# A change to a kernel

A Trainium2 kernel in Tile for eight cores. Each change is traced through the code before it is run; then its result is given, and at the end why.

## The inputs

From the reference program:

~~~python
kernel_name = 'mk_decoder_preln_d1_seqx_r8_2707fd'
~~~

The reference program's inputs, by name, type and shape, before any split over the cores:

~~~text
x: bfloat16 [16, 128, 256]
fside_S2_0: bfloat16 [128]
ctx_2048: bfloat16 [16, 128, 256]
L0_attn_W_Q: bfloat16 [16, 256, 128]
L0_attn_b_Q: bfloat16 [16, 128]
L0_attn_W_K: bfloat16 [16, 256, 128]
L0_attn_b_K: bfloat16 [16, 128]
L0_attn_W_V: bfloat16 [16, 256, 128]
L0_attn_b_V: bfloat16 [16, 128]
L0_attn_W_O: bfloat16 [16, 128, 256]
L0_attn_b_O: bfloat16 [256]
L0_xattn_k: bfloat16 [16, 256]
L0_ffn_gate_w: bfloat16 [16, 256]
L0_ffn_expert_gate_up: bfloat16 [16, 352, 256]
L0_ffn_expert_down: bfloat16 [16, 256, 176]
L0_ffn_shared_gate_up: bfloat16 [1408, 256]
L0_ffn_shared_down: bfloat16 [256, 704]
L0_ffn_shared_gate_vec: bfloat16 [1, 256]
~~~

## The kernel

This version passes the check below.

~~~python
from contextlib import ExitStack
import ml_dtypes
import numpy as np
import concourse.bass as bass
from concourse import mybir
BF = mybir.dt.bfloat16
F32 = mybir.dt.float32
ACT = mybir.ActivationFunctionType
ALU = mybir.AluOpType
AX = mybir.AxisListType
BFN = ml_dtypes.bfloat16
AXES = ("core_a", "core_b", "hbm")
EPS = 1e-5
GROUP = [list(range(8))]
def input_shard_spec():
    return {
        "x": (AXES, None, None),
        "ctx_2048": (AXES, None, None),
        "L0_ffn_expert_gate_up": (AXES, None, None),
        "L0_ffn_shared_gate_up": (AXES, None),
        "L0_ffn_expert_down": (None, AXES, None),
        "L0_ffn_shared_down": (AXES, None),
    }
def _tables():
    f = np.arange(64)
    inv = 1.0 / 10000.0 ** (2 * f / 128.0)
    ang = np.outer(inv, np.arange(128))
    s0 = 128.0 ** -0.25
    cos, sin = np.tile(np.cos(ang) * s0, (2, 2)), np.tile(np.sin(ang) * s0, (2, 2))
    rope = np.concatenate([cos, sin, -sin, cos], 1)
    ident = np.eye(128)
    q = np.arange(128) % 64
    mask_a = np.where(np.arange(64)[None, :] <= q[:, None], 0.0, -1e30)
    mask_b = np.where(np.arange(128)[None, :] <= 64 + q[:, None], 0.0, -1e30)
    bd = np.kron(np.eye(16), np.ones((8, 8)))
    z = np.zeros((128, 184))
    for b in range(2):
        for j in range(8):
            z[b * 64 + j * 8:b * 64 + j * 8 + 8, 56 + b * 64 + j] = 1.0
    const = np.concatenate([ident, mask_a, mask_b, bd, z, rope], 1)
    ex = np.kron(np.eye(16), np.ones((1, 8)))
    return const.astype(BFN), ex.astype(BFN)
def kernel(tc, ins, outs):
    nc = tc.nc
    out = outs[0]
    x, ctxi, fside = ins["x"], ins["ctx_2048"], ins["fside_S2_0"]
    WQ, WK, WV, WO = (ins["L0_attn_W_" + s] for s in "QKVO")
    bQ, bK, bV, bO = (ins["L0_attn_b_" + s] for s in "QKVO")
    kx = ins["L0_xattn_k"]
    gw, egu, edn = ins["L0_ffn_gate_w"], ins["L0_ffn_expert_gate_up"], ins["L0_ffn_expert_down"]
    sgu, sdn, svec = ins["L0_ffn_shared_gate_up"], ins["L0_ffn_shared_down"], ins["L0_ffn_shared_gate_vec"]
    const_np, ex_np = _tables()
    const_d = nc.inline_tensor(const_np, name="const_tab")
    exp_d = nc.inline_tensor(ex_np, name="exp_tab")
    kpad_d = nc.dram_tensor("kpad_d", [16, 384], BF)
    sy, pe, ve, sc, gp = nc.sync, nc.tensor, nc.vector, nc.scalar, nc.gpsimd
    with ExitStack() as es:
        P1 = es.enter_context(tc.tile_pool(name="p1", bufs=1))
        W = es.enter_context(tc.tile_pool(name="work", bufs=2))
        PS = es.enter_context(tc.tile_pool(name="ps", bufs=2, space=bass.MemoryType.PSUM))
        xnat = P1.tile([128, 2, 256], BF, name="xnat")
        sy.dma_start(out=xnat[:], in_=x[:, :, :].rearrange("b q c -> q b c"))
        NC = const_np.shape[1]
        const = P1.tile([128, 632], BF, name="const")
        sc.dma_start(out=const[:], in_=const_d[:, 0:632])
        ident = const[:, 0:128]
        mask_a = const[:, 128:192]
        mask_b = const[:, 192:320]
        bd = const[:, 320:448]
        zsel = const[:, 448:632]
        brow2 = P1.tile([8, 2, 256], BF, name="brow2")
        for i, bsrc in enumerate((bQ, bK)):
            sc.dma_start(out=brow2[:, i, :], in_=bsrc[:, :].rearrange("(a b) d -> a (b d)", b=2))
        kf = P1.tile([16, 256], BF, name="kf")
        sc.dma_start(out=kf[:], in_=kx[:, :])
        ropet = P1.tile([128, 1024], BF, name="ropet")
        sc.dma_start(out=ropet[:], in_=const_d[:, 632:1656])
        rope = ropet[:].rearrange("p (e c t) -> p e c t", e=2, c=2)
        gr = P1.tile([17, 256], BF, name="gr")
        sc.dma_start(out=gr[0:16, :], in_=gw[:, :])
        sc.dma_start(out=gr[16:17, :], in_=svec[:, :])
        expm = P1.tile([16, 128], BF, name="expm")
        sc.dma_start(out=expm[:], in_=exp_d[:, :])
        brow = P1.tile([16, 128], BF, name="brow")
        sc.dma_start(out=brow[:], in_=bV[:, :])
        wqk = [P1.tile([128, 2, 2, 4, 128], BF, name=f"wqk{g}", tag=f"wqk{g}") for g in range(4)]
        wq, wk = [w[:, 0] for w in wqk], [w[:, 1] for w in wqk]
        wv = [P1.tile([128, 4, 2, 128], BF, name=f"wv{g}") for g in range(4)]
        w1r = P1.tile([88, 8, 256], BF, name="w1r", tag="w1r")
        s1r = P1.tile([88, 2, 256], BF, name="s1r")
        def ldqk(dst, src, g):
            for k in range(2):
                sy.dma_start(out=dst[g][:, k],
                             in_=src[g * 4:(g + 1) * 4].rearrange("n (p k) d -> k p n d", k=2)[k])
        def ldv(g):
            sy.dma_start(out=wv[g][:].rearrange("p n k d -> p n (k d)"),
                         in_=WV[g * 4:(g + 1) * 4].rearrange("n (p k) d -> p n (k d)", k=2))
        for g in range(4):
            ldqk(wq, WQ, g)
            ldqk(wk, WK, g)
            if g == 0:
                bo_r = P1.tile([1, 256], BF, name="bo_r")
                sy.dma_start(out=bo_r[:], in_=bO[:].unsqueeze(0))
        ldv(0)
        ldv(1)
        ldv(2)
        ldv(3)
        w2sh = P1.tile([32, 3520], BF, name="w2sh", tag="x2e")
        sy.dma_start(out=w2sh[:, 0:2816].rearrange("p (e i) -> p e i", e=16), in_=edn[:, :, :].rearrange("e p i -> p e i"))
        sy.dma_start(out=w2sh[:, 2816:3520], in_=sdn[:, :])
        sy.dma_start(out=w1r[:], in_=egu[:, :, :].rearrange("e r c -> (e r) c").rearrange("(a p) c -> p a c", p=88))
        sy.dma_start(out=s1r[:], in_=sgu[:, :].rearrange("(a p) c -> p a c", p=88))
        cx = P1.tile([128, 2, 256], BF, name="cx")
        xres = P1.tile([128, 2, 256], BF, name="xres")
        for dst, src in ((cx, ctxi), (xres, x)):
            for b in range(2):
                sy.dma_start(out=dst[b * 64:(b + 1) * 64], in_=src[b].rearrange("(t q) c -> q t c", t=2))
        fs = P1.tile([128, 2], BF, name="fs")
        for b in range(2):
            sy.dma_start(out=fs[b * 64:(b + 1) * 64, :], in_=fside[:].rearrange("(t q) -> q t", t=2))
        wo = P1.tile([128, 16, 256], BF, name="wo")
        for h in range(2):
            sy.dma_start(out=wo[:, h * 8:(h + 1) * 8], in_=WO[h * 8:(h + 1) * 8].rearrange("n d m -> d n m"))
        ones = P1.tile([1, 256], BF, name="ones")
        ve.memset(ones[:], 1.0)
        mhalf = P1.tile([128, 1], F32, name="mhalf")
        gp.memset(mhalf[:], -0.5)
        def layernorm(src, dst):
            st = W.tile([128, 6], F32, tag="lnst", name="lnst")
            mv = W.tile([128, 2], F32, tag="lnmv", name="lnmv")
            ve.bn_stats(out=st[:], in_=src)
            ve.bn_aggr(out=mv[:], in_=st[:])
            r2 = W.tile([128, 1], F32, tag="lnr2", name="lnr2")
            ve.tensor_scalar(out=mv[:, 1:2], in0=mv[:, 1:2], scalar1=EPS, scalar2=None, op0=ALU.add)
            gp.tensor_tensor(out=r2[:], in0=mv[:, 1:2], in1=mhalf[:], op=ALU.pow)
            ve.tensor_scalar(out=dst, in0=src, scalar1=mv[:, 0:1], scalar2=r2[:, 0:1],
                             op0=ALU.subtract, op1=ALU.mult)
        def mtile(shape, tag="m", dt=F32):
            return PS.tile(shape, dt, tag=tag, name="ps_" + tag, bufs=1 if tag in ("tpa", "tph") else 2)
        bsb = P1.tile([128, 2, 2, 8], F32, name="bsb")
        bvT = P1.tile([128, 16], F32, name="bvT")
        ptb = mtile([128, 32], "tph", BF)
        for i in range(2):
            for eo in range(2):
                pe.transpose(ptb[:, (i * 2 + eo) * 8:(i * 2 + eo + 1) * 8], brow2[:, i, eo::2], ident[0:8, 0:8])
        ve.tensor_copy(out=bsb[:].rearrange("p a b c -> p (a b c)"), in_=ptb[:, 0:32])
        xnT = P1.tile([128, 2, 2, 128], BF, name="xnT")
        st0 = P1.tile([128, 2, 6], F32, name="st0")
        mv0 = P1.tile([128, 2, 2], F32, name="mv0")
        rs0 = P1.tile([128, 2], F32, name="rs0")
        for b in range(2):
            ve.bn_stats(out=st0[:, b, :], in_=xnat[:, b, :])
        for b in range(2):
            ve.bn_aggr(out=mv0[:, b, :], in_=st0[:, b, :])
        ve.tensor_scalar(out=rs0[:], in0=mv0[:, :, 1], scalar1=EPS, scalar2=None, op0=ALU.add)
        gp.tensor_tensor(out=rs0[:], in0=rs0[:], in1=mhalf[:].to_broadcast([128, 2]), op=ALU.pow)
        for b in range(2):
            xn = W.tile([128, 256], BF, tag="xn", name="xn")
            ve.tensor_scalar(out=xn[:], in0=xnat[:, b, :], scalar1=mv0[:, b, 0:1], scalar2=rs0[:, b:b + 1],
                             op0=ALU.subtract, op1=ALU.mult)
            pt = mtile([128, 2, 128], "tpa" if b else "tph", BF)
            for k in range(2):
                pe.transpose(pt[:, k, :], xn[:, k::2], ident)
            ve.tensor_copy(out=xnT[:, :, b, :], in_=pt[:])
        kz = P1.tile([16, 384], BF, name="kz")
        gp.memset(kz[:], 0.0)
        gp.tensor_copy(out=kz[:, 0:256], in_=kf[:, 255::-1])
        gp.dma_start(out=kpad_d[:, :], in_=kz[:])
        x1r = P1.tile([128, 16, 256], BF, name="x1r")
        for b in range(2):
            for j in range(8):
                p0 = b * 64 + j * 8
                sy.dma_start(out=x1r[p0:p0 + 8, :, :], in_=ctxi[b].rearrange("(h i) l -> i h l", i=8))
        tt = P1.tile([128, 16, 256], BF, name="tt")
        kb = kpad_d[:, :]
        for h in range(2):
            sy.dma_start(out=tt[:, h * 8:(h + 1) * 8],
                         in_=bass.AP(tensor=kb.tensor, offset=kb.offset + h * 8 * 384, ap=[[1, 128], [384, 8], [1, 256]]))
        qkr = P1.tile([128, 2, 8, 2, 256], BF, name="qkr")
        qr, kr = qkr[:, 0], qkr[:, 1]
        def proj_qk(pr):
            g, o = pr // 2, (pr % 2) * 2
            for i, wt in enumerate((wq, wk)):
                pq = mtile([128, 2, 256], "acc" if i else "m")
                for eo in range(2):
                    for k in range(2):
                        lw = wt[g][:, k].rearrange("p n d -> p (n d)")[:, o * 128 + eo:(o + 2) * 128:2]
                        pe.matmul(pq[:, eo, :], lhsT=lw, rhs=xnT[:, k].rearrange("p b q -> p (b q)"),
                                  start=(k == 0), stop=(k == 1))
                eo_s = W.tile([128, 2, 256], BF, tag="eo", bufs=3, name="eo")
                for eo in range(2):
                    sc.activation(out=eo_s[:, eo, :], in_=pq[:, eo, :], func=ACT.Identity,
                                  bias=bsb[:, i, eo, pr:pr + 1], scale=1.0)
                ab = W.tile([128, 2, 2, 256], BF, tag="ab", bufs=3, name="ab")
                ve.tensor_tensor(out=ab[:], in0=eo_s[:].unsqueeze(2).to_broadcast([128, 2, 2, 256]), in1=rope,
                                 op=ALU.mult)
                abf = ab[:].rearrange("p e c t -> p e (c t)")
                eng = gp if i == 1 else ve
                eng.tensor_tensor(out=qkr[:, i, pr].rearrange("p c t -> p (c t)"), in0=abf[:, 0], in1=abf[:, 1],
                                  op=ALU.add)
        def bv_ops():
            ptv = mtile([128, 16], "tph", BF)
            pe.transpose(ptv[:], brow[:], ident[0:16, 0:16])
            ve.tensor_copy(out=bvT[:], in_=ptv[:])
        vs = P1.tile([128, 2, 16, 128], BF, name="vs")
        def proj_v(g):
            for b in range(2):
                pv = mtile([128, 512], "acc" if b else "m")
                for k in range(2):
                    pe.matmul(pv[:], lhsT=xnT[:, k, b, :], rhs=wv[g][:, :, k, :], start=(k == 0), stop=(k == 1))
                (ve.tensor_copy if b else sc.copy)(out=vs[:, b, g * 4:(g + 1) * 4, :], in_=pv[:].rearrange("p (n d) -> p n d", n=4))
        mine_e = P1.tile([128, 4, 352], BF, name="mine_e")
        mine_s = P1.tile([128, 2, 176], BF, name="mine_s")
        w1e = P1.tile([128, 4, 8, 352], BF, name="w1e")
        w1s = P1.tile([128, 2, 1472], BF, name="w1s")
        mine_d = P1.tile([128, 28, 32], BF, name="mine_d")
        w2T = P1.tile([128, 8, 28, 32], BF, name="w2T")
        def shard_w():
            gp.memset(mine_d[64:128, 27, :], 0.0)
            ve.memset(w1s[:, :, 1408:1472], 0.0)
            for k in range(2):
                pt = mtile([128, 880], "acc", BF)
                for e in range(2):
                    for gu in range(2):
                        for h in range(2):
                            c0 = gu * 352 + e * 176 + h * 88
                            pe.transpose(pt[:, c0:c0 + 88], w1r[:, e * 4 + gu * 2 + h, k * 128:(k + 1) * 128],
                                         ident[0:88, 0:88])
                for h in range(2):
                    pe.transpose(pt[:, 704 + h * 88:792 + h * 88], s1r[:, h, k * 128:(k + 1) * 128],
                                 ident[0:88, 0:88])
                with tc.issue_after(last_pT[0].ins if hasattr(last_pT[0], "ins") else last_pT[0]):
                  ve.tensor_copy(out=mine_e[:, 2 * k:2 * k + 2, :], in_=pt[:, 0:704].rearrange("p (g f) -> p g f", g=2))
                ve.tensor_copy(out=mine_s[:, k, :], in_=pt[:, 704:880])
            pt = mtile([128, 28, 32], "acc", BF)
            for j in range(28):
                n = 64 if j == 27 else 128
                src = w2sh[:, j:2816:22] if j < 22 else w2sh[:, 2816 + (j - 22) * 128:2816 + (j - 22) * 128 + n]
                pe.transpose(pt[0:n, j, :], src, ident[0:32, 0:32])
            ve.tensor_copy(out=mine_d[:, 0:27, :], in_=pt[:, 0:27, :])
            ve.tensor_copy(out=mine_d[0:64, 27, :], in_=pt[0:64, 27, :])
            w1s_v = w1s[:, :, 0:1408].rearrange("p k (r f) -> p k r f", r=8)
            with tc.collective(replica_groups=GROUP, shared_outs=[w1e[:], w1s[:], w2T[:]], sems=3) as cc:
                r0, r1, r2 = cc.sems
                i0 = cc.remote_dma_broadcast_einops(w1e[:], mine_e[:], remote_sem=r0, repeat="R p a f -> S p a R f")
                i1 = cc.remote_dma_broadcast_einops(w1s_v, mine_s[:], remote_sem=r1, repeat="R p a f -> S p a R f")
                i2 = cc.remote_dma_broadcast_einops(w2T[:], mine_d[:], remote_sem=r2, repeat="R p a f -> S p R a f")
                cc.wait_inc(r0, i0, acquire=[w1e[:]])
                cc.wait_inc(r1, i1, acquire=[w1s[:]])
                cc.wait_inc(r2, i2, acquire=[w2T[:]])
        zT = P1.tile([128, 2, 16, 128], BF, name="zT")
        last_pn, last_pT = {}, {}
        def attn_group(t, par, prs):
            nh = len(prs)
            L = 64 * (t + 1)
            ps = mtile([128, nh, L], "s")
            mask = mask_a if t == 0 else mask_b
            pe.matmul(ps[:], lhsT=ident, rhs=mask.unsqueeze(1).to_broadcast([128, nh, L]), start=True, stop=False,
                      skip_group_check=True)
            sl = slice(par * 64, par * 64 + 64)
            for u, pr in enumerate(prs):
                for b in range(2):
                    for c in range(2):
                        q0 = b * 128 + t * 64
                        pe.matmul(ps[b * 64:(b + 1) * 64, u, :], lhsT=qr[sl, pr, c, q0:q0 + 64],
                                  rhs=kr[sl, pr, c, b * 128:b * 128 + L], start=False, stop=(c == 1),
                                  skip_group_check=True)
            nm = W.tile([128, 4], F32, tag="nm", name="nm")
            ve.tensor_reduce(out=nm[:], in_=ps[:], axis=AX.X, op=ALU.max, negate=True)
            p_s = W.tile([128, nh, L], BF, tag="p_s", name="p_s", bufs=2)
            rsum = W.tile([128, 4], F32, tag="rsum", name="rsum")
            for u in range(nh):
                sc.activation(out=p_s[:, u, :], in_=ps[:, u, :], func=ACT.Exp, bias=nm[:, u:u + 1], scale=1.0,
                              accum_out=rsum[:, u:u + 1])
            rinv = W.tile([128, 4], F32, tag="rinv", name="rinv")
            ve.reciprocal(out=rinv[:], in_=rsum[:])
            pn = W.tile([128, nh, L], BF, tag="pn", name="pn")
            last_pn[t] = gp.tensor_tensor(out=pn[:], in0=p_s[:], in1=rinv[:].unsqueeze(2).to_broadcast([128, nh, L]), op=ALU.mult)
            yield
            ptp = mtile([L, nh, 128], "tpa", BF)
            for u in range(nh):
                pe.transpose(ptp[:, u, :], pn[:, u, :], ident)
            pT = W.tile([128, 4, 128], BF, tag="pT", name="pT")
            last_pT[t] = ve.tensor_copy(out=pT[0:L], in_=ptp[:])
            pz = mtile([128, 4, 128], "m")
            for u in range(4):
                n = prs[u] * 2 + par
                for b in range(2):
                    bs = slice(b * 64, (b + 1) * 64)
                    pe.matmul(pz[:, u, bs], lhsT=vs[0:L, b, n, :], rhs=pT[0:L, u, bs], start=True, stop=True)
            n0 = prs[0] * 2 + par
            if t == 0 and n0 < 8:
                ve.tensor_tensor(out=zT[:, t, n0:n0 + 7:2, :], in0=pz[:],
                                 in1=bvT[:, n0:n0 + 7:2].unsqueeze(2).to_broadcast([128, 4, 128]), op=ALU.add)
            else:
                for u in range(4):
                    n = n0 + 2 * u
                    sc.activation(out=zT[:, t, n, :], in_=pz[:, u, :], func=ACT.Identity, bias=bvT[:, n:n + 1], scale=1.0)
            yield
        skx = P1.tile([128, 2, 256], BF, name="skx")
        x2T = P1.tile([128, 2, 2, 128], BF, name="x2T")
        x2e = P1.tile([128, 2, 2, 128, 8], BF, name="x2e", tag="x2e")
        def ctx_ops(t):
            ve.tensor_scalar(out=skx[:, t, :], in0=cx[:, t, :], scalar1=fs[:, t:t + 1], scalar2=None, op0=ALU.mult)
            pt = mtile([128, 2, 128], "tph", BF)
            for mb in range(2):
                pe.transpose(pt[:, mb, :], cx[:, t, mb * 128:(mb + 1) * 128], ident)
            for mb in range(2):
                ve.tensor_copy(out=x2T[:, t, mb, :].rearrange("p (h b j) -> p b h j", h=8, b=2),
                               in_=pt[:, mb].rearrange("p (b h j) -> p b h j", b=2, h=8))
        def expand_ops(t):
            with tc.issue_after(last_pn[t].ins if hasattr(last_pn[t], "ins") else last_pn[t]):
                for mb in range(2):
                    gp.tensor_copy(out=x2e[:, t, mb], in_=x2T[:, t, mb, :].unsqueeze(2).to_broadcast([128, 128, 8]))
        h1 = P1.tile([128, 2, 256], F32, name="h1")
        h2 = P1.tile([128, 2, 256], F32, name="h2")
        x3T = P1.tile([128, 2, 2, 128], BF, name="x3T")
        kv = P1.tile([128, 2, 16, 8, 8], BF, name="kv", tag="w1r")
        wmix = P1.tile([128, 2, 4, 128], BF, name="wmix")
        gT = P1.tile([128, 2, 17], BF, name="gT")
        vecb = P1.tile([128, 2, 128], BF, name="vecb")
        def gate_ops():
            pt = mtile([128, 2, 18], "tph", BF)
            for k in range(2):
                pe.transpose(pt[:, k, 0:17], gr[:, k * 128:(k + 1) * 128], ident[0:17, 0:17])
            ve.tensor_copy(out=gT[:], in_=pt[:, :, 0:17])
            ve.tensor_copy(out=vecb[:], in_=gT[:, :, 16:17].to_broadcast([128, 2, 128]))
        def hyena(t):
            po = mtile([128, 256], "acc")
            for i in range(16):
                n = (i // 8) * 8 + (i % 4) * 2 + (i // 4) % 2
                pe.matmul(po[:], lhsT=zT[:, t, n, :], rhs=wo[:, n, :], start=(i == 0), stop=False)
            pe.matmul(po[:], lhsT=ones[:, 0:128], rhs=bo_r[:], start=False, stop=True)
            ve.tensor_tensor(out=h1[:, t, :], in0=po[:], in1=xres[:, t, :], op=ALU.add)
            v = W.tile([128, 256], BF, tag="v", name="v")
            layernorm(h1[:, t, :], v[:])
            yield
            pt = mtile([128, 2, 128], "tph", BF)
            for mb in range(2):
                pe.transpose(pt[:, mb, :], v[:, mb * 128:(mb + 1) * 128], ident)
            vT = W.tile([128, 2, 128], BF, tag="vT", name="vT")
            for mb in range(2):
                sc.copy(out=vT[:, mb, :].rearrange("p (h b i) -> p b h i", h=8, b=2),
                        in_=pt[:, mb].rearrange("p (b h i) -> p b h i", b=2, h=8))
                ve.tensor_tensor(
                    out=kv[:, mb], in0=x2e[:, t, mb].rearrange("p (a j) i -> p a j i", j=8),
                    in1=vT[:, mb, :].rearrange("p (a i) -> p a i", i=8).unsqueeze(2).to_broadcast([128, 16, 8, 8]),
                    op=ALU.mult)
            sx = W.tile([128, 256], BF, tag="sx", name="sx")
            gp.tensor_tensor(out=sx[:], in0=v[:], in1=skx[:, t, :], op=ALU.mult)
            pd = mtile([128, 256], "tpa" if t else "m")
            pe.matmul(pd[:], lhsT=bd, rhs=sx[:], start=True, stop=True)
            skc = W.tile([128, 256], BF, tag="skc", name="skc")
            ve.tensor_tensor(out=skc[:], in0=pd[:], in1=cx[:, t, :], op=ALU.mult)
            yield
            pacc = mtile([128, 256], "acc")
            kvv = kv[:].rearrange("p m (h b) j i -> p m h (b j i)", b=2)
            for hh in range(4):
                py = mtile([128, 2, 256], ("acc" if hh % 2 else "tpa") if t else "m")
                for u in range(2):
                    h = hh * 2 + u
                    hg = t * 8 + h
                    pe.matmul(py[:, u, :], lhsT=kvv[:, 0, h, :], rhs=tt[:, hg, 255::-1], start=True, stop=False)
                    pe.matmul(py[:, u, 128:256], lhsT=kvv[:, 1, h, :], rhs=tt[:, hg, 255:127:-1], start=False,
                              stop=True)
                yx = W.tile([128, 2, 256], BF, tag="yx", name="yx")
                ve.tensor_tensor(out=yx[:], in0=py[:], in1=x1r[:, t * 8 + hh * 2:t * 8 + hh * 2 + 2, :], op=ALU.mult)
                for u in range(2):
                    h = hh * 2 + u
                    pe.matmul(pacc[:], lhsT=zsel[:, 56 - 8 * h:184 - 8 * h], rhs=yx[:, u, :], start=(h == 0),
                              stop=False)
                yield
            pe.matmul(pacc[:], lhsT=ident, rhs=skc[:], start=False, stop=True)
            ve.tensor_tensor(out=h2[:, t, :], in0=pacc[:], in1=h1[:, t, :], op=ALU.add)
            x3 = W.tile([128, 256], BF, tag="x3", name="x3")
            layernorm(h2[:, t, :], x3[:])
            pt = mtile([128, 2, 128], "tph", BF)
            for k in range(2):
                pe.transpose(pt[:, k, :], x3[:, k * 128:(k + 1) * 128], ident)
            ve.tensor_copy(out=x3T[:, t], in_=pt[:])
            yield
            pl = mtile([128, 16], "tpa")
            for k in range(2):
                pe.matmul(pl[:], lhsT=x3T[:, t, k, :], rhs=gT[:, k, 0:16], start=(k == 0), stop=(k == 1))
            m8 = W.tile([128, 8], F32, tag="m8", name="m8")
            ve.max(out=m8[:], in_=pl[:])
            nh_ = W.tile([128, 1], F32, tag="nh", name="nh")
            ve.tensor_scalar(out=nh_[:], in0=m8[:, 0:1], scalar1=-0.5, scalar2=None, op0=ALU.mult)
            tx = W.tile([128, 16], F32, tag="tx", name="tx")
            sc.activation(out=tx[:], in_=pl[:], func=ACT.Tanh, bias=nh_[:, 0:1], scale=0.5)
            td = W.tile([128, 16], F32, tag="td", name="td")
            ve.tensor_scalar(out=td[:], in0=tx[:], scalar1=-1.0, scalar2=1.0, op0=ALU.mult, op1=ALU.add)
            ex = W.tile([128, 16], F32, tag="ex", name="ex")
            ve.reciprocal(out=td[:], in_=td[:])
            ve.scalar_tensor_tensor(out=ex[:], in0=tx[:], scalar=1.0, in1=td[:], op0=ALU.add, op1=ALU.mult)
            em = W.tile([128, 16], F32, tag="em", name="em")
            es_ = W.tile([128, 1], F32, tag="es", name="es")
            ve.scalar_tensor_tensor(out=em[:], in0=pl[:], scalar=m8[:, 3:4], in1=ex[:], op0=ALU.is_ge, op1=ALU.mult,
                                    accum_out=es_[:])
            cw = W.tile([128, 16], BF, tag="cw", name="cw")
            er = W.tile([128, 1], F32, tag="er", name="er")
            ve.reciprocal(out=er[:], in_=es_[:])
            ve.tensor_scalar(out=cw[:], in0=em[:], scalar1=er[:, 0:1], scalar2=None, op0=ALU.mult)
            ptc = mtile([16, 128], "tph", BF)
            pe.transpose(ptc[:], cw[:], ident)
            cwT = W.tile([16, 128], BF, tag="cwT", name="cwT")
            ve.tensor_copy(out=cwT[:], in_=ptc[:])
            pc = mtile([128, 2, 128], "tpa")
            pe.matmul(pc[:, 0, :], lhsT=expm[:], rhs=cwT[:], start=True, stop=True)
            for k in range(2):
                pe.matmul(pc[:, 1, :], lhsT=vecb[:, k, :], rhs=x3T[:, t, k, :], start=(k == 0), stop=(k == 1))
            ve.tensor_copy(out=wmix[:, t, 0:2, :], in_=pc[:, 0:1, :].to_broadcast([128, 2, 128]))
            th = W.tile([128, 128], F32, tag="th", name="th")
            sc.activation(out=th[:], in_=pc[:, 1, :], func=ACT.Tanh, scale=0.5)
            ve.tensor_scalar(out=wmix[:, t, 2:4, :], in0=th[:].unsqueeze(1).to_broadcast([128, 2, 128]),
                             scalar1=0.5, scalar2=0.5, op0=ALU.mult, op1=ALU.add)
            yield
        def ffn(t):
            py2 = mtile([128, 256], "acc")
            yield
            for j0 in range(0, 28, 4):
                pgt = mtile([128, 4, 128], "m")
                put = mtile([128, 4, 128], "s")
                for gu, dstp in enumerate((pgt, put)):
                    for q in range(4):
                        j = j0 + q
                        for k in range(2):
                            if j < 22:
                                lw = w1e[:, 2 * k + gu].rearrange("p r f -> p (r f)")[:, j::22]
                            else:
                                c0 = gu * 704 + (j - 22) * 128
                                lw = w1s[:, k, c0:c0 + 128]
                            pe.matmul(dstp[:, q, :], lhsT=lw, rhs=x3T[:, t, k, :], start=(k == 0), stop=(k == 1))
                sg = W.tile([128, 4, 128], BF, tag="sg", name="sg")
                sc.activation(out=sg[:], in_=pgt[:], func=ACT.Silu)
                s2 = W.tile([128, 4, 128], BF, tag="s2", name="s2", bufs=3)
                ve.tensor_tensor(out=s2[:], in0=put[:], in1=sg[:], op=ALU.mult)
                if j0 < 20:
                    wb = wmix[:, t, 0:1, :].to_broadcast([128, 4, 128])
                elif j0 == 20:
                    wb = wmix[:, t]
                else:
                    wb = wmix[:, t, 2:3, :].to_broadcast([128, 4, 128])
                hT = W.tile([128, 4, 128], BF, tag="hT", name="hT", bufs=4)
                (ve if t else gp).tensor_tensor(out=hT[:], in0=s2[:], in1=wb, op=ALU.mult)
                for q in range(4):
                    j = j0 + q
                    pe.matmul(py2[:], lhsT=hT[:, q, :], rhs=w2T[:, :, j, :], start=(j == 0), stop=(j == 27))
                yield
            mine = P1.tile([128, 256], BF, name=f"mine{t}")
            every = P1.tile([128, 8, 256], BF, name=f"every{t}", tag="x2e" if t else "w1r")
            ve.tensor_tensor(out=mine[:], in0=py2[:], in1=h2[:, t, :], op=ALU.add)
            with tc.collective(replica_groups=GROUP, shared_outs=[every[:]], sems=1) as cc:
                (recv,) = cc.sems
                inc = cc.remote_dma_broadcast_einops(every[:], mine[:], remote_sem=recv, repeat="R p f -> S p R f")
                cc.wait_inc(recv, inc, acquire=[every[:]])
            for b in range(2):
                dst = out[:, t * 64:(t + 1) * 64, :].rearrange("(r b) q f -> b q r f", b=2)[b]
                sy.dma_start(out=dst, in_=every[b * 64:(b + 1) * 64, :, :])
            yield
        def step(g, n=1):
            for _ in range(n):
                next(g, None)
        at = {(t, i): attn_group(t, i % 2, [0, 1, 2, 3] if i < 2 else [4, 5, 6, 7]) for t in range(2) for i in range(4)}
        h0, h1_, f0, f1 = hyena(0), hyena(1), ffn(0), ffn(1)
        for pr in range(7):
            proj_qk(pr)
        step(at[0, 0])
        proj_qk(7)
        step(at[0, 1])
        for g in range(4):
            proj_v(g)
        bv_ops()
        step(at[0, 2])
        step(at[0, 0])
        step(at[0, 3])
        step(at[0, 1])
        step(at[0, 2])
        step(at[0, 3])
        shard_w()
        ctx_ops(0)
        expand_ops(0)
        gate_ops()
        step(at[1, 0])
        step(at[1, 1])
        step(h0)
        step(at[1, 0])
        step(at[1, 1])
        step(h0)
        ctx_ops(1)
        step(at[1, 2])
        step(at[1, 3])
        step(h0, 5)
        step(at[1, 2])
        step(at[1, 3])
        expand_ops(1)
        step(h0, 9)
        step(h1_, 7)
        step(f0, 4)
        step(h1_, 9)
        step(f0, 9)
        step(f1, 20)
~~~

## The check

Each version is built for the chip and then run in the instruction-level simulator with its race detector on. The run must end, and the outputs must be finite and agree with the reference within bounds. A version can fail by a data race, a semaphore race, a deadlock, NaN or inf, wrong values, a read of memory that it has not written, or a refusal by the build. The simulator fills memory that was never written with NaN and refuses most reads of bytes that still belong to an earlier tile. Tile gives a tile its slot at its first write; tiles of one tag take their slots in the order in which the code first writes them, while other ready work may be reordered; a deadlock over slots is found when the kernel is built. The race detector takes semaphore waits and drains, with what follows from them, as order. Queue order serves between TensorE's matmuls and transposes, except in the row-tile case below; on another engine it does not order a compute instruction's write after an earlier compute instruction's read, whatever the distance. It also counts as data races, when nothing orders them, two engines on one PSUM bank and 32-partition quadrant, reads included; two matmuls from different row tiles of one tiling mode into one bank and quadrant; and two Pool instructions in which different Q7 cores both read or both write the same 16 partitions, the cores being counted from each operand's start partition. A wait on an engine's compute instruction covers its earlier compute instructions. Most reads of SBUF or PSUM bytes last written under another tensor's name are refused, padding included.

## Change 1, to the kernel above

~~~diff
--- before.py
+++ after.py
@@ -105,7 +105,7 @@
         ldv(1)
         ldv(2)
         ldv(3)
-        w2sh = P1.tile([32, 3520], BF, name="w2sh", tag="x2e")
+        w2sh = P1.tile([32, 3520], BF, name="w2sh")
         sy.dma_start(out=w2sh[:, 0:2816].rearrange("p (e i) -> p e i", e=16), in_=edn[:, :, :].rearrange("e p i -> p e i"))
         sy.dma_start(out=w2sh[:, 2816:3520], in_=sdn[:, :])
         sy.dma_start(out=w1r[:], in_=egu[:, :, :].rearrange("e r c -> (e r) c").rearrange("(a p) c -> p a c", p=88))
@@ -217,7 +217,7 @@
         w2T = P1.tile([128, 8, 28, 32], BF, name="w2T")
         def shard_w():
             gp.memset(mine_d[64:128, 27, :], 0.0)
-            ve.memset(w1s[:, :, 1408:1472], 0.0)
+            gp.memset(w1s[:, :, 1408:1472], 0.0)
             for k in range(2):
                 pt = mtile([128, 880], "acc", BF)
                 for e in range(2):
@@ -229,16 +229,20 @@
                 for h in range(2):
                     pe.transpose(pt[:, 704 + h * 88:792 + h * 88], s1r[:, h, k * 128:(k + 1) * 128],
                                  ident[0:88, 0:88])
-                with tc.issue_after(last_pT[0].ins if hasattr(last_pT[0], "ins") else last_pT[0]):
-                  ve.tensor_copy(out=mine_e[:, 2 * k:2 * k + 2, :], in_=pt[:, 0:704].rearrange("p (g f) -> p g f", g=2))
+                yield
+                ve.tensor_copy(out=mine_e[:, 2 * k:2 * k + 2, :], in_=pt[:, 0:704].rearrange("p (g f) -> p g f", g=2))
                 ve.tensor_copy(out=mine_s[:, k, :], in_=pt[:, 704:880])
+                yield
             pt = mtile([128, 28, 32], "acc", BF)
             for j in range(28):
                 n = 64 if j == 27 else 128
                 src = w2sh[:, j:2816:22] if j < 22 else w2sh[:, 2816 + (j - 22) * 128:2816 + (j - 22) * 128 + n]
                 pe.transpose(pt[0:n, j, :], src, ident[0:32, 0:32])
+            yield
             ve.tensor_copy(out=mine_d[:, 0:27, :], in_=pt[:, 0:27, :])
             ve.tensor_copy(out=mine_d[0:64, 27, :], in_=pt[0:64, 27, :])
+            yield
+        def send_w():
             w1s_v = w1s[:, :, 0:1408].rearrange("p k (r f) -> p k r f", r=8)
             with tc.collective(replica_groups=GROUP, shared_outs=[w1e[:], w1s[:], w2T[:]], sems=3) as cc:
                 r0, r1, r2 = cc.sems
@@ -265,8 +269,10 @@
                         pe.matmul(ps[b * 64:(b + 1) * 64, u, :], lhsT=qr[sl, pr, c, q0:q0 + 64],
                                   rhs=kr[sl, pr, c, b * 128:b * 128 + L], start=False, stop=(c == 1),
                                   skip_group_check=True)
+            yield
             nm = W.tile([128, 4], F32, tag="nm", name="nm")
             ve.tensor_reduce(out=nm[:], in_=ps[:], axis=AX.X, op=ALU.max, negate=True)
+            yield
             p_s = W.tile([128, nh, L], BF, tag="p_s", name="p_s", bufs=2)
             rsum = W.tile([128, 4], F32, tag="rsum", name="rsum")
             for u in range(nh):
@@ -282,6 +288,7 @@
                 pe.transpose(ptp[:, u, :], pn[:, u, :], ident)
             pT = W.tile([128, 4, 128], BF, tag="pT", name="pT")
             last_pT[t] = ve.tensor_copy(out=pT[0:L], in_=ptp[:])
+            yield
             pz = mtile([128, 4, 128], "m")
             for u in range(4):
                 n = prs[u] * 2 + par
@@ -289,7 +296,7 @@
                     bs = slice(b * 64, (b + 1) * 64)
                     pe.matmul(pz[:, u, bs], lhsT=vs[0:L, b, n, :], rhs=pT[0:L, u, bs], start=True, stop=True)
             n0 = prs[0] * 2 + par
-            if t == 0 and n0 < 8:
+            if t == 0:
                 ve.tensor_tensor(out=zT[:, t, n0:n0 + 7:2, :], in0=pz[:],
                                  in1=bvT[:, n0:n0 + 7:2].unsqueeze(2).to_broadcast([128, 4, 128]), op=ALU.add)
             else:
@@ -309,7 +316,7 @@
                 ve.tensor_copy(out=x2T[:, t, mb, :].rearrange("p (h b j) -> p b h j", h=8, b=2),
                                in_=pt[:, mb].rearrange("p (b h j) -> p b h j", b=2, h=8))
         def expand_ops(t):
-            with tc.issue_after(last_pn[t].ins if hasattr(last_pn[t], "ins") else last_pn[t]):
+            if True:
                 for mb in range(2):
                     gp.tensor_copy(out=x2e[:, t, mb], in_=x2T[:, t, mb, :].unsqueeze(2).to_broadcast([128, 128, 8]))
         h1 = P1.tile([128, 2, 256], F32, name="h1")
@@ -325,15 +332,28 @@
                 pe.transpose(pt[:, k, 0:17], gr[:, k * 128:(k + 1) * 128], ident[0:17, 0:17])
             ve.tensor_copy(out=gT[:], in_=pt[:, :, 0:17])
             ve.tensor_copy(out=vecb[:], in_=gT[:, :, 16:17].to_broadcast([128, 2, 128]))
+        def lnorm_steps(src, dst):
+            st = W.tile([128, 6], F32, tag="lnst", name="lnst")
+            mv = W.tile([128, 2], F32, tag="lnmv", name="lnmv")
+            ve.bn_stats(out=st[:], in_=src)
+            ve.bn_aggr(out=mv[:], in_=st[:])
+            r2 = W.tile([128, 1], F32, tag="lnr2", name="lnr2")
+            ve.tensor_scalar(out=mv[:, 1:2], in0=mv[:, 1:2], scalar1=EPS, scalar2=None, op0=ALU.add)
+            gp.tensor_tensor(out=r2[:], in0=mv[:, 1:2], in1=mhalf[:], op=ALU.pow)
+            yield
+            ve.tensor_scalar(out=dst, in0=src, scalar1=mv[:, 0:1], scalar2=r2[:, 0:1],
+                             op0=ALU.subtract, op1=ALU.mult)
         def hyena(t):
             po = mtile([128, 256], "acc")
             for i in range(16):
                 n = (i // 8) * 8 + (i % 4) * 2 + (i // 4) % 2
                 pe.matmul(po[:], lhsT=zT[:, t, n, :], rhs=wo[:, n, :], start=(i == 0), stop=False)
+                if i == 11:
+                    yield
             pe.matmul(po[:], lhsT=ones[:, 0:128], rhs=bo_r[:], start=False, stop=True)
             ve.tensor_tensor(out=h1[:, t, :], in0=po[:], in1=xres[:, t, :], op=ALU.add)
             v = W.tile([128, 256], BF, tag="v", name="v")
-            layernorm(h1[:, t, :], v[:])
+            yield from lnorm_steps(h1[:, t, :], v[:])
             yield
             pt = mtile([128, 2, 128], "tph", BF)
             for mb in range(2):
@@ -342,12 +362,15 @@
             for mb in range(2):
                 sc.copy(out=vT[:, mb, :].rearrange("p (h b i) -> p b h i", h=8, b=2),
                         in_=pt[:, mb].rearrange("p (b h i) -> p b h i", b=2, h=8))
+            sx = W.tile([128, 256], BF, tag="sx", name="sx")
+            ve.tensor_tensor(out=sx[:], in0=v[:], in1=skx[:, t, :], op=ALU.mult)
+            yield
+            for mb in range(2):
                 ve.tensor_tensor(
                     out=kv[:, mb], in0=x2e[:, t, mb].rearrange("p (a j) i -> p a j i", j=8),
                     in1=vT[:, mb, :].rearrange("p (a i) -> p a i", i=8).unsqueeze(2).to_broadcast([128, 16, 8, 8]),
                     op=ALU.mult)
-            sx = W.tile([128, 256], BF, tag="sx", name="sx")
-            gp.tensor_tensor(out=sx[:], in0=v[:], in1=skx[:, t, :], op=ALU.mult)
+            yield
             pd = mtile([128, 256], "tpa" if t else "m")
             pe.matmul(pd[:], lhsT=bd, rhs=sx[:], start=True, stop=True)
             skc = W.tile([128, 256], BF, tag="skc", name="skc")
@@ -355,16 +378,24 @@
             yield
             pacc = mtile([128, 256], "acc")
             kvv = kv[:].rearrange("p m (h b) j i -> p m h (b j i)", b=2)
-            for hh in range(4):
-                py = mtile([128, 2, 256], ("acc" if hh % 2 else "tpa") if t else "m")
+            pys = {}
+            def conv(hh):
+                py = pys[hh] = mtile([128, 2, 256], ("acc" if hh % 2 else "tpa") if t else "m")
                 for u in range(2):
                     h = hh * 2 + u
                     hg = t * 8 + h
                     pe.matmul(py[:, u, :], lhsT=kvv[:, 0, h, :], rhs=tt[:, hg, 255::-1], start=True, stop=False)
                     pe.matmul(py[:, u, 128:256], lhsT=kvv[:, 1, h, :], rhs=tt[:, hg, 255:127:-1], start=False,
                               stop=True)
+            conv(0)
+            conv(1)
+            yield
+            for hh in range(4):
                 yx = W.tile([128, 2, 256], BF, tag="yx", name="yx")
-                ve.tensor_tensor(out=yx[:], in0=py[:], in1=x1r[:, t * 8 + hh * 2:t * 8 + hh * 2 + 2, :], op=ALU.mult)
+                ve.tensor_tensor(out=yx[:], in0=pys[hh][:], in1=x1r[:, t * 8 + hh * 2:t * 8 + hh * 2 + 2, :],
+                                 op=ALU.mult)
+                if hh < 2:
+                    conv(hh + 2)
                 for u in range(2):
                     h = hh * 2 + u
                     pe.matmul(pacc[:], lhsT=zsel[:, 56 - 8 * h:184 - 8 * h], rhs=yx[:, u, :], start=(h == 0),
@@ -373,7 +404,7 @@
             pe.matmul(pacc[:], lhsT=ident, rhs=skc[:], start=False, stop=True)
             ve.tensor_tensor(out=h2[:, t, :], in0=pacc[:], in1=h1[:, t, :], op=ALU.add)
             x3 = W.tile([128, 256], BF, tag="x3", name="x3")
-            layernorm(h2[:, t, :], x3[:])
+            yield from lnorm_steps(h2[:, t, :], x3[:])
             pt = mtile([128, 2, 128], "tph", BF)
             for k in range(2):
                 pe.transpose(pt[:, k, :], x3[:, k * 128:(k + 1) * 128], ident)
@@ -388,19 +419,21 @@
             ve.tensor_scalar(out=nh_[:], in0=m8[:, 0:1], scalar1=-0.5, scalar2=None, op0=ALU.mult)
             tx = W.tile([128, 16], F32, tag="tx", name="tx")
             sc.activation(out=tx[:], in_=pl[:], func=ACT.Tanh, bias=nh_[:, 0:1], scale=0.5)
+            yield
             td = W.tile([128, 16], F32, tag="td", name="td")
             ve.tensor_scalar(out=td[:], in0=tx[:], scalar1=-1.0, scalar2=1.0, op0=ALU.mult, op1=ALU.add)
+            ve.reciprocal(out=td[:], in_=td[:])
             ex = W.tile([128, 16], F32, tag="ex", name="ex")
-            ve.reciprocal(out=td[:], in_=td[:])
             ve.scalar_tensor_tensor(out=ex[:], in0=tx[:], scalar=1.0, in1=td[:], op0=ALU.add, op1=ALU.mult)
             em = W.tile([128, 16], F32, tag="em", name="em")
             es_ = W.tile([128, 1], F32, tag="es", name="es")
             ve.scalar_tensor_tensor(out=em[:], in0=pl[:], scalar=m8[:, 3:4], in1=ex[:], op0=ALU.is_ge, op1=ALU.mult,
                                     accum_out=es_[:])
-            cw = W.tile([128, 16], BF, tag="cw", name="cw")
             er = W.tile([128, 1], F32, tag="er", name="er")
             ve.reciprocal(out=er[:], in_=es_[:])
+            cw = W.tile([128, 16], BF, tag="cw", name="cw")
             ve.tensor_scalar(out=cw[:], in0=em[:], scalar1=er[:, 0:1], scalar2=None, op0=ALU.mult)
+            yield
             ptc = mtile([16, 128], "tph", BF)
             pe.transpose(ptc[:], cw[:], ident)
             cwT = W.tile([16, 128], BF, tag="cwT", name="cwT")
@@ -442,7 +475,7 @@
                 else:
                     wb = wmix[:, t, 2:3, :].to_broadcast([128, 4, 128])
                 hT = W.tile([128, 4, 128], BF, tag="hT", name="hT", bufs=4)
-                (ve if t else gp).tensor_tensor(out=hT[:], in0=s2[:], in1=wb, op=ALU.mult)
+                (ve if t or j0 >= 16 else gp).tensor_tensor(out=hT[:], in0=s2[:], in1=wb, op=ALU.mult)
                 for q in range(4):
                     j = j0 + q
                     pe.matmul(py2[:], lhsT=hT[:, q, :], rhs=w2T[:, :, j, :], start=(j == 0), stop=(j == 27))
@@ -462,40 +495,67 @@
             for _ in range(n):
                 next(g, None)
         at = {(t, i): attn_group(t, i % 2, [0, 1, 2, 3] if i < 2 else [4, 5, 6, 7]) for t in range(2) for i in range(4)}
-        h0, h1_, f0, f1 = hyena(0), hyena(1), ffn(0), ffn(1)
+        h0, h1_, f0, f1, sh = hyena(0), hyena(1), ffn(0), ffn(1), shard_w()
+        A = [at[0, i] for i in range(4)]
+        B = [at[1, i] for i in range(4)]
         for pr in range(7):
             proj_qk(pr)
-        step(at[0, 0])
+        step(A[0], 3)
         proj_qk(7)
-        step(at[0, 1])
+        step(A[1], 3)
         for g in range(4):
             proj_v(g)
         bv_ops()
-        step(at[0, 2])
-        step(at[0, 0])
-        step(at[0, 3])
-        step(at[0, 1])
-        step(at[0, 2])
-        step(at[0, 3])
-        shard_w()
-        ctx_ops(0)
-        expand_ops(0)
-        gate_ops()
-        step(at[1, 0])
-        step(at[1, 1])
-        step(h0)
-        step(at[1, 0])
-        step(at[1, 1])
-        step(h0)
-        ctx_ops(1)
-        step(at[1, 2])
-        step(at[1, 3])
-        step(h0, 5)
-        step(at[1, 2])
-        step(at[1, 3])
+        E = mybir.EngineType
+        with tc.manual_schedule(engines={E.PE, E.DVE, E.Activation}):
+            step(A[2], 2)
+            step(A[0])
+            step(A[2])
+            step(A[3], 2)
+            step(A[0])
+            step(A[1])
+            step(A[3])
+            step(A[1])
+            ctx_ops(0)
+            expand_ops(0)
+            step(sh)
+            step(A[2])
+            step(B[0], 2)
+            step(A[2])
+            step(sh, 2)
+            step(h0)
+            step(A[3])
+            step(B[0])
+            step(sh, 2)
+            step(A[3])
+            send = None
+            step(h0)
+            step(B[1], 2)
+            step(B[0])
+            step(B[1])
+            step(sh)
+            gate_ops()
+            step(h0, 2)
+            step(B[0])
+            step(h0)
+            step(B[1])
+            step(h0, 2)
+            step(B[1])
+            step(h0, 2)
+            step(B[2])
+            step(h0, 2)
+            step(B[2], 2)
+            ctx_ops(1)
+            step(B[3])
+            step(h0)
+            step(B[3], 2)
+            step(h0, 3)
+            step(B[2], 2)
+            step(B[3], 2)
+            step(h0)
+        send_w()
         expand_ops(1)
-        step(h0, 9)
-        step(h1_, 7)
+        step(h1_, 13)
         step(f0, 4)
         step(h1_, 9)
         step(f0, 9)
~~~

### Trace

1. The diff, in order.
- `w2sh` loses `tag="x2e"`: it gets its own 7040 bytes, and the `x2e` tag keeps `x2e` and `every1`.
- The `w1s[:, :, 1408:1472]` memset moves from `ve` to `gp`.
- `shard_w` becomes a generator with 6 yields (tag `acc`); the collective moves to `send_w`; one `issue_after` goes.
- `attn_group` gets 5 yields: scores, `nm`, `pn`, `pT`, `zT`. The t=0 `zT` write is always on `ve`.
- `expand_ops` loses `issue_after`.
- `lnorm_steps` is `layernorm` with a yield. `hyena` gets 16 yields, `sx` moves to `ve`, and conv 0 and 1 run ahead under `pys`.
- `td`/`ex` and `cw`/`er` are reordered.
- In `ffn`, `hT` is on `ve` for j0 >= 16.
- The driver runs a block `tc.manual_schedule(engines={PE, DVE, Activation})`, then `send_w`, `expand_ops(1)`, `step(h1_, 13)`.

2. SBUF space. Bytes per partition in `p1`:
- xnat 1024, const 1264, brow2 1024, kf 512, ropet 2048, gr 512, expm and brow 512: 6896.
- wqk 16384, wv 8192, w1r tag 4096, s1r 1024, bo_r 512, x2e tag 8192, w2sh 7040: 52336.
- cx, xres, fs 2052, wo 8192, ones and mhalf 516, bsb and bvT 192, xnT 1024, st0/mv0/rs0 72, kz 768: 65152.
- x1r 8192, tt 8192, qkr 16384, vs 8192, mine_e 2816, mine_s 704: 109632.
- w1e 22528, w1s 5888, mine_d 1792, w2T 14336, zT 8192: 162368.
- skx and x2T 2048, h1 and h2 4096, x3T 1024, wmix 2048, gT and vecb 580, two `mine` 1024: 173188.

The work pool: xn 1024, ln tiles 72, eo 3072, ab 6144, nm/rsum/rinv 96, p_s, pn and pT 6144, v, vT, sx and skc 4096, yx 2048, x3 1024, the router's small tiles 664, cwT 512, th 1024, sg 2048, s2 3072, hT 4096: 35136. The sum is 208324. Rounding small tiles to 32 bytes adds about 540, giving 208864. The Trainium skill's SBUF page gives 224 - 16, about 208 KiB. It fits by about 4 KB.

3. The memset on Pool. It writes SBUF, which is legal. Does it touch what the broadcast writes? `w1s_v` covers columns 0:1408, the memset 1408:1472, and the last shared lhsT, c0 = 704 + 640 = 1344 to 1472, reads both. The memset is traced at sh step 1, ahead of the collective that names `w1s[:]`, so the dependency is recorded. Its neighbour `gp.memset(mine_d[64:128, 27, :])` starts at partition 64 and this one at 0, so core 0 and core 4 both touch partitions 64-79. The bytes are different tensors. The same `mine_d` memset already ran in a passing version among start-0 Pool instructions with which it shares no data. How the builder orders such a pair is not printed, so a small risk remains.

4. Do the steps exhaust the generators, in the order of the data?
- A[0] 3+1+1 and A[1] 3+1+1; A[2] 2+1+1+1; A[3] 2+1+1+1: each 5.
- B[0] 2+1+1+1, B[1] 2+1+1+1, B[2] 1+2+2, B[3] 1+2+2: each 5.
- sh 1+2+2+1 = 6.
- h0 1+1+2+1+2+2+2+1+3+1 = 16. h1_ 13+9 covers 16.

Nothing is left undone.

5. Is `zT` written before `po` reads it? For i = 0..7, n is 0..7 (A[0], A[1]); for i = 8..11, n is 8, 10, 12, 14 (A[2]). A[2]'s fifth step precedes `step(h0)`. Heads 9..15 are A[3]'s, whose last step precedes the second `step(h0)`. For h1_, all B steps are done. The slice 9:16:2 yields 9, 11, 13, 15, four heads, matching `pz`. Closed.

6. Slots under `acc` (2): sh's first `pt`, then the second at sh step 3, then `po`. `po` needs the first freed, by the copies of sh step 2, which are earlier. The third `pt` at sh step 5 needs the second freed, at sh step 4. `po` is read in h0 step 2 and the third `pt` in sh step 6; `pacc` is first written in h0 step 8. No cycle.

7. Slots under `s`, `pn`, `pT`, `tpa`, `tph`. `pn` (2): A[0] and A[1] are live on entry; A[2]'s is written after A[0]'s transposes and A[3]'s after A[1]'s; B[0]'s follows A[2]'s and A[3]'s fourth steps. `s`: each score tile is freed at step 3 and at most two are live. `pT` lives from step 4 to 5, never more than two. `tpa` (1): `ptp` is filled and emptied in one step; `pl` spans h0 steps 14 and 15, run together in `step(h0, 3)` before B[2]'s `ptp`. `tph` users are each contained in a step.

8. Slots under `m` (2), the tight place. `step(h0, 2)` reaches step 7, so `pys[0]` and `pys[1]` hold both slots. Next comes `step(B[1])`, whose `pz` needs a third, before the `yx` that frees `pys[0]` is traced. Does PE wait for ever? PE order: conv(0), conv(1), pz, conv(2), pacc. DVE's next instruction after `skc` is `yx` for hh=0, because B[1]'s t=1 `zT` writes are `sc.activation`. That `yx` needs only conv(0), ahead of pz on PE. So DVE frees `pys[0]`, pz takes it, ACT empties it. conv(2) takes the slot of pz or of `pys[1]`, which the second `yx` frees from conv(1) alone. conv(3) gets the other. The third `yx` reuses the first's slot after the `pacc` matmuls behind conv(2). No cycle exists if the order is kept per engine, as the `engines=` set indicates; an order fixed across engines would deadlock here. The implementation is not printed.

9. h1_ with t=1: conv(0) in `tpa`, conv(1) in `acc`, `pacc` in `acc`, conv(2) in `tpa` after `yx` 0 is traced, conv(3) in `acc` after `yx` 1. First writes in `acc` run `pys[1]`, `pacc`, `pys[3]`, at most two live. `py2` comes after step 13, with `pacc` already read into `h2`.

10. Tag `w1r`: `w1r` is last read at sh step 3, `kv` first written at h0 step 5, `every0` after h1_. `x2e` now has no predecessor in its slot; `x2e[:, 0]` is written by `expand_ops(0)` before h0 and `x2e[:, 1]` by `expand_ops(1)` before h1_. The dropped `issue_after` edges were ordering only. No unwritten read appears.

11. Accumulation. The open `po` is interleaved with others' `start=True` matmuls. The skill's PSUM page says `first_mm` clears its own bank only, and two live PSUM tiles never share a bank. conv(2) lies beside the open `pacc` in another tag. Within `py`, group u=0 has stopped before u=1 clears the bits. Sums hold.

12. Moved operations. `sx` takes `v` and `skx[:, 0]`, both SBUF from partition 0, and `skx` comes from `ctx_ops(0)` earlier. `hT` on DVE reads `s2` and `wmix`, also from partition 0. The DVE `zT` add has one PSUM input, `pz`. `er` is still computed before `cw` uses it, and `td`'s reciprocal before `ex`. Values are unchanged.

13. `send_w` runs after all copies to `mine_e`, `mine_s`, `mine_d` and before the first `ffn` read of `w1e`; its `acquire` waits travel with it.

14. Weighing. No certain fault was found. The riskiest access is B[1]'s `pz` while `pys[0]` and `pys[1]` fill tag `m`; it closes with `ve.tensor_tensor(out=yx[:], in0=pys[hh][:], ...)`, which no pending PE work holds back. Smaller risks are the 4 KB of SBUF margin and the Pool memset pair. The forecast is a pass, with deadlock the likeliest alternative.

Verdict before the run: it passes the check (chance of passing: 80 in 100).

### Result

The version passed the check.

## Why change 1 passed

A near version deadlocked:

~~~text
concourse.bass_interp.DeadlockException: Deadlock detected!
Tile every0_1390 (needed by I-1392, InstRemoteDMABroadcastHostgenTriggerAnt from kernel.py::486) is waiting for a slot of tag 'w1r' of pool 'p1' (bufs=1); all of that tag's slots are held by kv_243.
Tile ps_tpa_989 (needed by I-990, InstMatmult from kernel.py::288) is waiting for a slot of tag 'tpa' of pool 'ps' (bufs=1); all of that tag's slots are held by ps_tpa_980.
Tile ps_s_1217 (needed by I-1226, InstMatmult from kernel.py::466) is waiting for a slot of tag 's' of pool 'ps' (bufs=2); all of that tag's slots are held by ps_s_1161, ps_s_1189.
[cut]
~~~

From that version to this one:

~~~diff
--- before.py
+++ after.py
@@ -550,7 +550,6 @@
             step(h0)
             step(B[3], 2)
-            step(h0, 2)
+            step(h0, 3)
             step(B[2], 2)
-            step(h0)
             step(B[3], 2)
             step(h0)
~~~

The place closest to breaking is tag `tpa`, with `bufs=1`. In `hyena(0)`, step 14 writes `pl`, and its last reader, `ve.scalar_tensor_tensor(out=em[:], in0=pl[:], ...)`, comes in step 15. `B[2]`'s fourth step fills `ptp` under the same tag, and `last_pT[t] = ve.tensor_copy(out=pT[0:L], in_=ptp[:])` empties it. Here h0 stands at 12, so `step(h0, 3)` carries it through 15, and `pl` is free before `step(B[2], 2)` runs steps 4 and 5.

The near version has `step(h0, 2)`, which stops at 14. PE then waits to put `ptp` in the slot of `pl`. DVE holds the `pT` copy ahead of the `em` instruction, so the copy waits for PE and `em` waits behind the copy.

The message says this: `ps_tpa_989`, needed by the matmult I-990 at `kernel.py::288`, the `ptp` transpose, waits for a slot held by `ps_tpa_980`, which is likely `pl`. The `w1r` and `s` entries belong to later work and likely follow from it.

The deciding rule is from the code and the message: under `manual_schedule` PE and DVE likely keep the traced order, so a one-slot tile's last reader must not be traced behind an instruction of its own engine that waits for the next tile; tracing it before the next tile's filler ensures this.

The trace in hindsight. Step 7 decided it: it placed `pl` in h0 steps 14 and 15 and closed it with `step(h0, 3)` before `B[2]`'s `ptp`, the lines in which the near version differs.

Step 11 is false: "conv(2) lies beside the open `pacc` in another tag". `conv(2)` is issued before the first `pacc` matmul; `conv(3)` is the one beside the open `pacc`, and at t=1 it shares tag `acc`, in the other slot.

Step 8 left open how the order is kept across engines, and step 3 how the builder handles the Pool memset pair; both rested on unprinted builder code. The pass settles them for the checker, but not for the chip. Step 14 ranked tag `m` above `tpa`.

To carry over. When generators are interleaved by hand under a manual schedule, count the yields of each and check, for every tag with one slot, that the last reader of the live tile is traced before the step that fills the next one.
